# A change to a kernel

A Trainium2 kernel in raw Bass. Each change is traced through the code before it is run; then its result is given, and at the end why.

## The inputs

From the reference program:

~~~python
kernel_name = 'mk_prb_d1_jaxref_r4_c3cc49'
_drawn_inputs = setup_inputs
def setup_inputs(seed: int=0):
    np.random.seed(seed)
    _w = jnp.asarray
    def _L0_attn_setup():
        import jax, jax.numpy as jnp
        import numpy as np
        N_HEAD = 16
        N_EMBED = 512
        N_BLOCK = 512
        THETA = 10000.0
        def _rope_cos_sin(n_head, head_dim):
            freqs = THETA ** (-(jnp.arange(0, head_dim, 2, dtype=jnp.float32) / head_dim))
            t = jnp.arange(n_head, dtype=jnp.float32)
            ang = jnp.outer(t, freqs)
            return (jnp.cos(ang)[None, :, None, :], jnp.sin(ang)[None, :, None, :])
        def _apply_rope(x, cos, sin):
            B, H, T, hd = x.shape
            xp = x.reshape(B, H, T, hd // 2, 2)
            a, b = (xp[..., 0], xp[..., 1])
            out = jnp.stack([a * cos - b * sin, a * sin + b * cos], axis=-1)
            return out.reshape(B, H, T, hd)
        key = jax.random.key(seed)
        ks = jax.random.split(key, 5)
        E = N_EMBED
        x = jax.random.normal(ks[0], (2, 512, E), dtype=jnp.float32)
        s = 1.0 / np.sqrt(E)
        w_attn = jax.random.normal(ks[1], (E, 3 * E), dtype=jnp.float32) * s
        b_attn = jnp.zeros((3 * E,), dtype=jnp.float32)
        w_proj = jax.random.normal(ks[2], (E, E), dtype=jnp.float32) * s
        b_proj = jnp.zeros((E,), dtype=jnp.float32)
        return {'x': x, 'w_attn': w_attn, 'b_attn': b_attn, 'w_proj': w_proj, 'b_proj': b_proj}
    _L0_attn_in = _L0_attn_setup()
    def _L0_ffn_setup():
        import jax, jax.numpy as jnp
        import numpy as np
        TOP_K = 2
        key = jax.random.key(seed)
        k1, k2, k3, k4 = jax.random.split(key, 4)
        B, S, H, I, E = (2, 256, 512, 352, 8)
        hidden_states = jax.random.normal(k1, (B, S, H), dtype=jnp.float32)
        gate_w = jax.random.normal(k2, (E, H), dtype=jnp.float32) * (1.0 / np.sqrt(H))
        w1 = jax.random.normal(k3, (E, 2 * I, H), dtype=jnp.float32) * (1.0 / np.sqrt(H))
        w2 = jax.random.normal(k4, (E, H, I), dtype=jnp.float32) * (1.0 / np.sqrt(I))
        return {'hidden_states': hidden_states, 'gate_w': gate_w, 'w1': w1, 'w2': w2}
    _L0_ffn_in = _L0_ffn_setup()
    _d = {'L0_attn_x': _L0_attn_in['x'], 'L0_attn_w_attn': _L0_attn_in['w_attn'], 'L0_attn_b_attn': _L0_attn_in['b_attn'], 'L0_attn_w_proj': _L0_attn_in['w_proj'], 'L0_attn_b_proj': _L0_attn_in['b_proj'], 'L0_ffn_gate_w': _L0_ffn_in['gate_w'], 'L0_ffn_w1': _L0_ffn_in['w1'], 'L0_ffn_w2': _L0_ffn_in['w2']}
    _x0 = _d['L0_attn_x']
    _d['L0_attn_x'] = jax.random.normal(jax.random.fold_in(jax.random.key(seed), 1), (2, 1024, 512), dtype=_x0.dtype)
    del _x0
    return _d
def setup_inputs(seed=0):
    import zlib
    import numpy as np
    out = dict(_drawn_inputs(seed))
    spreads = {'L0_attn_b_attn': (0.0, 0.8), 'L0_attn_b_proj': (0.0, 0.1)}
    factors = {}
    for name, (base, spread) in spreads.items():
        noise = np.random.default_rng([zlib.crc32(name.encode()), seed]).standard_normal(out[name].shape)
        drawn = base * np.exp(spread * noise) if base else spread * noise
        out[name] = jnp.asarray(drawn.astype(out[name].dtype))
    for name, factor in factors.items():
        out[name] = (out[name] * factor).astype(out[name].dtype)
    return out
~~~

## The kernel

This version passes the check below. Parts that the changes do not touch are left out, as marked.

~~~python
import concourse.bass as bass
from concourse import mybir
import itertools
from contextlib import ExitStack
F32 = mybir.dt.float32
F32R = mybir.dt.float32r
BF16 = mybir.dt.bfloat16
U32 = mybir.dt.uint32
I32 = mybir.dt.int32
ALU = mybir.AluOpType
ACT = mybir.ActivationFunctionType
AX = mybir.AxisListType
P = 128
B, S, D = 2, 1024, 512
T = B * S
H, HD = 16, 32
DK = D // P
CH = 512
NCH = T // CH
TPC = CH // P
NT = T // P
E, I, TOPK = 8, 352, 2
HG = P // HD
NG = H // HG
# ... lines 25 to 28 left out
SLOT_TILES = T * TOPK // P + E - 1
XW = D + 2
PAIR = 2
# ... lines 32 to 34 left out
EARLY = S // P
I_TILES = [(0, 128), (128, 128), (256, 96)]
def as_f32(ap):
    return ap.bitcast(F32)
# ... lines 39 to 47 left out
def project_qkv(nc, keep, scratch, x, w_attn, bias_qk, bias_qk_pair, bias_v, gate_t, rope_cos, rope_sin,
                rope_cos_col, rope_sin_col):
    ctx = ExitStack()
    with ctx:
# ... lines 52 to 57 left out
        turned = [keep["o_t"][:, i, :].rearrange("p (k n) -> p k n", n=D) for i in range(2)]
# ... lines 59 to 99 left out
        RING = 6
# ... lines 101 to 144 left out
        def _(sp):
# ... lines 146 to 152 left out
            def load_w(i):
                lo, hi = parts[i]
                sp.dma_start(w_raw[:, :, lo:hi], w_view[:, :, lo:hi]).then_inc(w_in[i], 16)
# ... lines 156 to 164 left out
            with sp.Fori(0, NCH) as c:
                sp.wait_ge(xn_done, (c + 1) * TPC)
                sp.dma_start(x_raw[:, bass.ds(c * TPC, TPC), 0:D], xn[:]).then_inc(xn_stored, 16)
                sp.wait_ge(v_ones, 1)
                for a in range(TPC):
                    sp.wait_ge(v_ready, c * TPC + (a + 1))
                    sp.dma_start(v_view[:, bass.ds(c * TPC + a, 1), :], st_v[:, a:a + 1].rearrange("p a i h d -> p a (i h d)")).then_inc(v_free[a], 16)
                for i in range(QK_TILES):
                    sp.wait_ge(st_ready, c * QK_TILES + (i + 1 + QK_TILES))
                    sp.dma_start(qk_hi_view[i, :, bass.ds(c * CH, CH)], as_f32(st_hi[:, i % STG, :])).then_inc(st_free[i % STG], 16)
                    sp.dma_start(qk_lo_view[i, :, bass.ds(c * CH, CH)], as_f32(st_lo[:, i % STG, :])).then_inc(st_free[i % STG], 16)
# ... lines 176 to 217 left out
        def _(act):
            act.dma_start(cos_row[:], rope_cos.partition_broadcast(P)).then_inc(rope_in, 16)
            act.dma_start(sin_row[:], rope_sin.partition_broadcast(P)).then_inc(rope_in, 16)
            act.dma_start(gate_raw[:], gate_t.rearrange("(k p) e -> p k e", p=P)).then_inc(gate_in, 16)
            act.dma_start(bias_v_row[:], bias_v.partition_broadcast(P)).then_inc(small_in, 16)
# ... lines 223 to 237 left out
            def qk_high(i):
                lo, hi = parts[1 + i]
                act.wait_ge(sum_done, i + 1)
                nc.scalar.copy(w_hi[:, :, lo:hi], w_raw[:, :, lo:hi]).then_inc(wqk_hi_done, 1)
            def chunk(c):
                first = isinstance(c, int)
# ... lines 244 to 269 left out
        def _(dve):
# ... lines 271 to 275 left out
            def invert(lo, hi, number):
                r, v, t = rstd[:, lo:hi], mean_var[:, lo:hi, 1], newton[:, lo:hi]
                dve.wait_ge(root_done, number)
# ... lines 279 to 283 left out
                dve.wait_ge(rstd_done, number)
# ... lines 285 to 298 left out
            def qk_sum(i):
                w = w_raw[:, :, parts[1 + i][0]:parts[1 + i][1]]
                dve.wait_ge(turn_done, i + 1)
                nc.vector.tensor_tensor(w, w, turned[i], ALU.add).then_inc(sum_done, 1)
            def qk_low(i):
                lo, hi = parts[1 + i]
                dve.wait_ge(wqk_hi_done, i + 1)
                nc.vector.tensor_tensor(w_lo[:, :, lo:hi], w_raw[:, :, lo:hi], as_f32(w_hi[:, :, lo:hi]), ALU.subtract).then_inc(wqk_done, 1)
# ... lines 307 to 314 left out
            nc.vector.tensor_tensor(gate_lo[:], gate_raw[:], as_f32(gate_hi[:]), ALU.subtract).then_inc(wlo_done, 1)
            def link_in_chunk(c, number, ins):
                ins.then_inc(choice, 1)
                dve.wait_ge(choice, c * CHOICE_LINKS + (number + 1))
# ... lines 319 to 355 left out
            def chunk(c):
                first = isinstance(c, int)
# ... lines 358 to 369 left out
                if first:
# ... lines 371 to 373 left out
                    nc.vector.tensor_tensor(bias_rot, bias_rot, bias_tmp, ALU.add).then_inc(bias_done, 1)
# ... lines 375 to 377 left out
                for a in range(TPC):
# ... lines 379 to 382 left out
                    nc.vector.tensor_tensor(st_v[:, a, :, 0:PAIR + 1:PAIR, :], banks[u % RING][:].rearrange(by_pair, h=PAIR, d=HD),
                                            bias_v_row[:].rearrange(by_pair, h=PAIR, d=HD), ALU.add).then_inc(v_ready, 1)
                    if first and a == 0:
                        qk_low(0)
                    if first and a == 1:
                        statistics(2)
                    if first and a == 2:
                        qk_sum(1)
                    if first and a == 3:
# ... lines 392 to 395 left out
                if first:
                    invert(TPC, NT, 2)
                for i in range(QK_TILES):
                    u = U_QK + i
                    dve.wait_ge(hi_done, c * HI + (DK + i + 1))
                    nc.vector.scalar_tensor_tensor(st_lo[:, i % STG, :], banks[u % RING][:], bias_rot[:, i:i + 1],
                                                   as_f32(st_hi[:, i % STG, :]), ALU.add, ALU.subtract).then_inc(st_ready, 1)
                    if first and i == 0:
# ... lines 404 to 409 left out
            with dve.Fori(1, NCH) as c:
                chunk(c)
        @block.tensor
        def _(pe):
# ... lines 414 to 416 left out
            def claim(c, u):
                if u >= RING:
                    sem, per, number = reads[u - RING]
                    pe.wait_ge(sem, c * per + (number + (QK_TILES if sem is st_ready else 0)))
# ... lines 421 to 431 left out
            with pe.Fori(0, NCH) as c:
# ... lines 433 to 464 left out
def route(nc, m, keep, count_banks):
    rank_ps, total_ps = count_banks
    iota_rows = m.sbuf("iota_rows", [P, NT], F32)
    iota_tile = m.sbuf("iota_tile", [1, SLOT_TILES], F32)
    before = m.sbuf("before", [P, P], BF16)
    ones = m.sbuf("ones16", [P, P], BF16)
    mask, both = keep["mask"], keep["both"]
# ... lines 472 to 479 left out
    passed = m.sbuf("passed", [1, SLOT_TILES, E], F32)
    owner = m.sbuf("owner", [1, 2, SLOT_TILES], F32)
# ... lines 482 to 485 left out
    def pool_part(pool):
        nc.gpsimd.iota(iota_rows[:], pattern=[[P, NT]], base=0, channel_multiplier=0,
                       allow_small_or_imprecise_dtypes=True).then_inc(consts, 1)
        nc.gpsimd.iota(iota_tile[:], pattern=[[1, SLOT_TILES]], base=0, channel_multiplier=0,
# ... lines 490 to 496 left out
    def pe_part(pe):
        pe.wait_ge(consts, 4)
        rows = both[:].rearrange("p a e -> p (a e)")
        nc.tensor.matmul(rank_ps[:, 0:NT * E], before[:], rows, start=True, stop=True).then_inc(counted, 1)
        nc.tensor.matmul(total_ps[:, 0:NT * E], ones[:], rows, start=True, stop=True).then_inc(counted, 1)
    def dve_part(dve):
# ... lines 503 to 513 left out
        at, step = 0, 1
        while step < NT:
            now, then = prefix[1 - at], prefix[at]
            link(V.tensor_tensor(now[:, NT // 2:, :], then[:, NT // 2:, :], then[:, NT // 2 - step:NT // 2 - step + NT, :], ALU.add))
            at, step = 1 - at, 2 * step
        upto_tile = prefix[at][:, NT // 2:, :]
        before_tile = prefix[at][:, NT // 2 - 1:NT // 2 - 1 + NT, :]
        link(V.tensor_tensor(over[:], upto_tile[:, NT - 1, :].unsqueeze(2).to_broadcast([P, E, NT]),
                             iota_rows[:].unsqueeze(1).to_broadcast([P, E, NT]), ALU.is_gt))
        link(V.tensor_reduce(tiles[:], over[:], AX.X, ALU.add))
        link(V.tensor_copy(upto[:, 0:1], tiles[:, 0:1]))
        for e in range(1, E):
            link(V.tensor_tensor(upto[:, e:e + 1], upto[:, e - 1:e], tiles[:, e:e + 1], ALU.add))
        link(V.tensor_tensor(base[:], upto[:], tiles[:], ALU.subtract))
        link(V.scalar_tensor_tensor(place[:], base[:].unsqueeze(1).to_broadcast([P, NT, E]), float(P),
                                    before_tile, ALU.mult, ALU.add))
        link(V.tensor_tensor(place[:], rank_ps[:, 0:NT * E].rearrange("p (a e) -> p a e", e=E), place[:], ALU.add))
# ... lines 531 to 533 left out
        link(V.tensor_reduce(slot_f[:].rearrange("p j a -> p (j a)"), picked[:].rearrange("p j a e -> p (j a) e"), AX.X, ALU.add))
        V.tensor_copy(keep["slot"][:], slot_f[:]).then_inc(slots_done, 1)
    def dve_owners(dve):
# ... lines 537 to 542 left out
        link(V.tensor_tensor(passed[:], upto[0:1, :].unsqueeze(1).to_broadcast([1, SLOT_TILES, E]),
                             iota_tile[:].unsqueeze(2).to_broadcast([1, SLOT_TILES, E]), ALU.is_le))
        link(V.tensor_reduce(owner[:, 0, :], passed[:], AX.X, ALU.add))
        link(V.tensor_scalar(owner[:, 1, :], owner[:, 0, :], float(E - 1), None, ALU.min))
        V.tensor_copy(keep["tile_expert"][:], owner[:, 1, :]).then_inc(owners_done, 1)
    return pool_part, pe_part, dve_part, dve_owners, slots_done, owners_done
def experts(nc, keep, scratch, x, b_proj, w1_t, w2_t, out):
    ctx = ExitStack()
    with ctx:
        m = Memory(nc, ctx)
        o_t, tile_expert = keep["o_t"], keep["tile_expert"]
        w1 = m.sbuf("w1", [P, E, DK, 2 * I], F32)
        w2 = m.sbuf("w2", [P, E, len(I_TILES), D], F32)
        wp = keep["w_proj"]
        bp = m.sbuf("bp", [P, D], F32)
        ident = m.sbuf("ident3", [P, P], F32)
        RES = 4
        LATE = NT - EARLY
        res = m.sbuf("res", [P, RES, D], F32)
        rows = m.sbuf("rows", [P, 2, D], F32)
        rows_t = [m.sbuf(f"rows_t{r}", [P, D], F32) for r in range(2)]
        gated = m.sbuf("gated", [P, I], F32)
        hidden = [m.sbuf(f"hidden{r}", [P, I], F32) for r in range(2)]
# ... lines 566 to 573 left out
        bp_in, weights_in = m.sem("bp_in"), [m.sem(f"weights_in{e}") for e in range(E)]
        expert_ready = m.sem("expert_ready")
        res_in = [m.sem(f"res_in{r}") for r in range(RES)]
        biased, proj_full, res_done = m.sem("biased"), m.sem("proj_full"), m.sem("res_done")
        rows_in = [m.sem(f"rows_in{r}") for r in range(2)]
        tag_in = [m.sem(f"tag_in{r}") for r in range(2)]
        acc_started = keep["acc_started"]
        added, stored = m.sem("added"), m.sem("stored")
        carried = m.sem("carried")
        turned, turned_read = m.sem("rows_turned"), m.sem("rows_t_done")
        gu_full, silu_done, hidden_done = m.sem("gu_full"), m.sem("silu_done"), m.sem("hidden_done")
        hid_turned, hid_read = m.sem("hid_turned"), m.sem("hid_t_done")
        y_full, y_read = m.sem("y_full"), m.sem("y_read")
        x_rows = x.rearrange("b (a p) d -> (b a) p d", p=P)
# ... lines 588 to 621 stand in the diff
            sp.wait_ge(stored, 16 * B)
        @block.gpsimd
        def _(pool):
            nc.gpsimd.memset(ident[:], 0.0).then_inc(pool_chain, 1)
            pool.wait_ge(pool_chain, 1)
            nc.gpsimd.affine_select(out=ident[:], in_=ident[:], compare_op=ALU.not_equal, fill=1.0, base=0,
                                    pattern=[[-1, P]], channel_multiplier=1).then_inc(ident_done, 1)
            pool.wait_ge(bp_in, 16)
            for a in range(LATE):
                pool.wait_ge(res_in[a % RES], 16 * (a // RES + 1))
                nc.gpsimd.tensor_tensor(res[:, a % RES, :], res[:, a % RES, :], bp[:], ALU.add).then_inc(biased, 1)
            for e in range(E):
                pool.wait_ge(weights_in[e], 3 * 16)
                pool.sem_inc(expert_ready, 1)
            def load_tag(i, r):
                pool.dma_start(tag[:, r:r + 1, :], in_rows[bass.ds(i, 1), :, D:XW].rearrange("a p d -> p a d")).then_inc(tag_in[r], 16)
            def tile(i, r, half):
                pool.wait_ge(y_read, i + 1)
                if past(i, 1):
                    pool.wait_ge(added, i * 16)
                if past(i, 2):
                    pool.wait_ge(carried, i - 1)
                nc.gpsimd.tensor_tensor(carrier[:, r:r + 1], ident[:, 0:1], ident[:, 0:1], ALU.mult).then_inc(carried, 1)
                pool.indirect_dma_start(out=scratch["acc"], out_offset=bass.IndirectOffsetOnAxis(
                    ap=tag[:, r, 0:1].bitcast(U32), axis=0), in_=y[:, r, :], in_offset=None, compute_op=ALU.add).then_inc(added, 16)
                if not (isinstance(i, int) and i == SLOT_TILES - 1):
                    load_tag(i + 1, 1 - r)
            load_tag(0, 0)
            pool.wait_ge(acc_started, 16 * NT)
            run_tiles(pool, tile)
# ... lines 652 to 658 stand in the diff
                    act.wait_ge(gu_full, 2 * (i - 1))
                nc.scalar.copy(rows_t[r][:], turn_ps[:]).then_inc(turned_read, 1)
            def y_to_sbuf(i, r, half):
                act.wait_ge(y_full, i + 1)
                act.wait_ge(tag_in[r], half * 16 + 16)
                if not early(i):
                    act.wait_ge(added, i * 16 - 16)
                nc.scalar.activation(y[:, r, :], down[r][:], ACT.Copy, scale=tag[:, r, 1:2]).then_inc(y_read, 1)
            def tile(i, r, half):
                if past(i, 2):
                    y_to_sbuf(i - 2, r, half - 1)
                act.wait_ge(gu_full, i * 2 + 1)
                if past(i, 1):
                    act.wait_ge(hidden_done, i)
# ... lines 673 to 687 stand in the diff
        def _(dve):
            for a in range(LATE):
                at = EARLY + a
                dve.wait_ge(proj_full, a + 1)
                dve.wait_ge(biased, a + 1)
                nc.vector.tensor_tensor(o_t[:, :, at * P:(at + 1) * P], gu[a % 2][a // 2 % 2][:].rearrange("p (g t) -> p g t", t=P),
                                        res[:, a % RES, :].rearrange("p (g t) -> p g t", t=P), ALU.add).then_inc(res_done, 1)
            def hidden_to_sbuf(i, r):
                dve.wait_ge(hid_turned, i + 1)
                if not early(i):
                    dve.wait_ge(y_full, i - 1)
                nc.vector.tensor_copy(hidden_t[r][:, 0:2, :], hid_ps[:, 0:2 * P].rearrange("p (k t) -> p k t", t=P))
                nc.vector.tensor_copy(hidden_t[r][0:I - 2 * P, 2, :], hid_ps[0:I - 2 * P, 2 * P:3 * P]).then_inc(hid_read, 1)
            def tile(i, r, half):
                if not (isinstance(i, int) and i == 0):
                    hidden_to_sbuf(i - 1, 1 - r)
                dve.wait_ge(silu_done, i + 1)
                dve.wait_ge(gu_full, i * 2 + 2)
                if not early(i):
                    dve.wait_ge(hid_turned, i - 1)
                nc.vector.tensor_tensor(hidden[r][:], gu[r][1][:, 0:I], gated[:], ALU.mult).then_inc(hidden_done, 1)
            run_tiles(dve, tile)
            hidden_to_sbuf(SLOT_TILES - 1, 0)
        @block.tensor
        def _(pe):
            def turn_rows(i, r, half):
                pe.wait_ge(rows_in[r], (half + 1) * 16)
                if not (isinstance(i, int) and i == 0):
                    pe.wait_ge(turned_read, i)
                for k in range(DK):
                    last = nc.tensor.transpose(turn_ps[:, k * P:(k + 1) * P], rows[:, r, k * P:(k + 1) * P], ident[:])
                last.then_inc(turned, 1)
            def up(i, r, e, j):
                for k in range(DK):
                    last = nc.tensor.matmul(gu[r][j][:, 0:I], rows_t[r][:, k * P:(k + 1) * P],
                                            w1[:, bass.ds(e, 1), k, j * I:(j + 1) * I].rearrange("p o n -> p (o n)"),
                                            start=(k == 0), stop=(k == DK - 1))
                last.then_inc(gu_full, 1)
            def turn_hidden(i, r):
                pe.wait_ge(hidden_done, i + 1)
                if not (isinstance(i, int) and i == 0):
                    pe.wait_ge(hid_read, i)
                for k, (at, n) in enumerate(I_TILES):
                    last = nc.tensor.transpose(hid_ps[0:n, k * P:(k + 1) * P], hidden[r][:, at:at + n], ident[:])
                last.then_inc(hid_turned, 1)
            def down_product(i, r, e):
                pe.wait_ge(hid_read, i + 1)
                if not early(i):
                    pe.wait_ge(y_read, i - 1)
                for k, (at, n) in enumerate(I_TILES):
                    last = nc.tensor.matmul(down[r][:], hidden_t[r][0:n, k, :],
                                            w2[0:n, bass.ds(e, 1), k, :].rearrange("p o n -> p (o n)"),
                                            start=(k == 0), stop=(k == len(I_TILES) - 1))
                last.then_inc(y_full, 1)
            def expert_of(i):
                return pe.value_load(tile_expert[0:1, bass.ds(i, 1)], min_val=0, max_val=E - 1)
            def tile(i, r, half):
                if past(i, 2):
                    before = expert_of(i - 2)
                e = expert_of(i)
                if past(i, 2):
                    down_product(i - 2, r, before)
                pe.wait_ge(turned_read, i + 1)
                if past(i, 2):
                    pe.wait_ge(hidden_done, i - 1)
                else:
                    pe.wait_ge(res_done, LATE)
                pe.wait_ge(expert_ready, e + 1)
                up(i, r, e, 0)
                if past(i, 1):
                    turn_hidden(i - 1, 1 - r)
                if not (isinstance(i, int) and i == SLOT_TILES - 1):
                    turn_rows(i + 1, 1 - r, half if r == 0 else half + 1)
                up(i, r, e, 1)
            pe.wait_ge(ident_done, 1)
            for a in range(LATE):
                at = EARLY + a
                if a >= 4:
                    pe.wait_ge(res_done, a - 3)
                if a == LATE - 1:
                    turn_rows(0, 0, 0)
                for g in range(NG):
                    last = nc.tensor.matmul(gu[a % 2][a // 2 % 2][:], o_t[:, g, at * P:(at + 1) * P], wp[:, g, :],
                                            start=(g == 0), stop=(g == NG - 1))
                last.then_inc(proj_full, 1)
            run_tiles(pe, tile)
            down_product(SLOT_TILES - 2, 1, expert_of(SLOT_TILES - 2))
            turn_hidden(SLOT_TILES - 1, 0)
            down_product(SLOT_TILES - 1, 0, expert_of(SLOT_TILES - 1))
def attend(nc, keep, scratch, x, w_proj, b_proj):
    PAIRS = HG // PAIR
    SETS = B * PAIRS
    ROUNDS = NG * SETS
    TQ = S // P
# ... lines 782 to 787 stand in the diff
    LOW_LAG = 1
    steps = [(c, j) for c in range(NC) for j in range((c + 1) * TPC)]
    NS = len(steps)
    diagonals = [k for k, (c, j) in enumerate(steps) if j >= c * TPC]
    units = [(h, t, c) for h in range(PAIR) for t in range(TQ) for c in range(t // TPC + 1)]
    NU = len(units)
    BATCH = 2
    NB = NS // BATCH
    PER = NU // NB
    RING = 3
# ... lines 798 to 800 left out
    PAGE = HG * S // P
    SLOTS = ROUNDS * NU
    TURN_SLOT = NU - LEAD + TURN_LAG
    def unit_at(slot):
        n, u = divmod(slot + LEAD, NU)
        return (n, u) if n < ROUNDS else None
    def turn_at(slot):
        n, rest = divmod(slot - TURN_SLOT, NU)
        return n if rest == 0 and 0 <= n < ROUNDS else None
# ... lines 810 to 815 left out
    place_of = {what: at for at, what in enumerate(places)}
    ctx = ExitStack()
    with ctx:
        m = Memory(nc, ctx)
        q_st = [m.sbuf(f"q_stack{i}", [P, PAIR, S], F32R) for i in range(SETS)]
        k_st = [m.sbuf(f"k_stack{i}", [P, PAIR, S], F32R) for i in range(SETS)]
        v_st = [m.sbuf(f"v_ones{i}", [P, TQ, PAIR + 1, HD], F32) for i in range(SETS)]
        probs = m.sbuf("probs", [P, PR, PAIR, CH], F32)
# ... lines 824 to 826 left out
        share_rows = m.sbuf("share_rows", [P, S], F32)
        mx = [m.sbuf(f"mx{i}", [P, PAIR, TQ], F32) for i in range(2)]
        mx_far = m.sbuf("mx_far", [P, PAIR, TQ - TPC], F32)
        masked_scores = [m.sbuf(f"masked_scores{r}", [P, CH], F32) for r in range(RING)]
        row_hi = m.sbuf("row_hi", [PAIR * TQ, P], F32R)
        row_lo = m.sbuf("row_lo", [PAIR * TQ, P], F32R)
# ... lines 833 to 836 left out
        o_t = keep["o_t"]
        res = keep["x_rows"][:, 0:EARLY, 0:D]
        bp = m.sbuf("bp_early", [P, D], F32)
# ... lines 840 to 844 left out
        w_proj_in = m.sem("w_proj_in")
# ... lines 846 to 848 left out
        qk_in = [m.sem(f"qk_in{i}") for i in range(SETS)]
        v_in = [m.sem(f"v_in{i}") for i in range(SETS)]
        row_in = m.sem("row_in")
        m_full, m_free = m.sem("m_full"), m.sem("m_free")
        far_done, mx_done, turned = m.sem("mx_far_done"), m.sem("mx_done"), m.sem("mx_turned")
# ... lines 854 to 856 left out
        pv_done = m.sem("pv_done")
# ... lines 858 to 862 left out
        bp_in, res_in, biased = m.sem("bp_early_in"), m.sem("res_early_in"), m.sem("biased_early")
        proj_full, res_done = m.sem("proj_early_full"), m.sem("res_early_done")
        acc_rows = scratch["acc"][0:T, :].rearrange("(a p) (g t) -> a p g t", p=P, t=P)
        QK_LOADS = 6
        OUTS = 2 * PAIR
        def stack_rows(name):
            return scratch[name].rearrange("(r h d) t -> r d h t", r=2, d=HD)
        v_rows = scratch["v"].rearrange("(a p) (i n) -> p a i n", p=P, n=(PAIR + 1) * HD)
        totals_flat = scratch["totals"].rearrange("s h t -> s (h t)").rearrange("s (p k) -> s p k", p=P)
        shares_flat = scratch["shares"].rearrange("s h t -> s (h t)").rearrange("s (p k) -> s p k", p=P)
        route_pool, route_pe, route_dve, route_owners, slots_done, owners_done = route(nc, m, keep, scores_t[0:2])
        block = ctx.enter_context(nc.Block())
        def set_of(n):
            return n % SETS, n // SETS
        def span_of(n):
            i, g = set_of(n)
            return g * B + i // PAIRS
        def stage_of(n, c):
            return (n * NC + c) % STAGES, (n * NC + c) // STAGES
# ... lines 882 to 904 stand in the diff
                for at, row in ((3 * HD, row_hi), (3 * HD + 1, row_lo)):
                    sp.dma_start(as_f32(q_st[i][at:at + 1, :, :].rearrange("o h (i t) -> o (h i) t", t=P)),
                                 as_f32(row[:])).then_inc(row_in, 16)
            def sort_out(n, c):
                i, g = set_of(n)
                b, pair = i // PAIRS, i % PAIRS
                slot, _ = stage_of(n, c)
                sp.wait_ge(staged, n * NC + c + 1)
                for h in range(PAIR):
                    head = pair * PAIR + h
                    sp.dma_start(scratch["totals"][span_of(n), head:head + 1, c * CH:(c + 1) * CH],
                                 stage[slot][(h + 1) * HD:(h + 1) * HD + 1, :]).then_inc(stage_out[slot], 16)
                for h in range(PAIR):
                    head = pair * PAIR + h
                    sp.dma_start(o_t[head * HD:(head + 1) * HD, g, b * S + c * CH:b * S + (c + 1) * CH],
                                 stage[slot][3 * h * HD:(3 * h + 1) * HD, :]).then_inc(stage_out[slot], 16)
# ... lines 921 to 923 left out
                sp.dma_start(totals[:], totals_flat[span]).then_inc(totals_in, 16)
            def store_shares(span):
                sp.wait_ge(shares_done, span + 1)
                sp.dma_start(shares_flat[span], shares[:]).then_inc(shares_out, 16)
            def spread_shares(span):
                sp.wait_ge(shares_out, 16 * (span + 1))
                if span:
                    sp.wait_ge(scaled, span)
# ... lines 932 to 954 stand in the diff
                    spread_shares(n // PAIRS - 1)
                if n % PAIRS == 0 and n:
                    load_totals(n // PAIRS - 1)
                sort_out(n, 0)
                if n + 1 < ROUNDS:
                    rows(n + 1)
                if n % PAIRS == 0 and n:
                    store_shares(n // PAIRS - 1)
            sort_out(ROUNDS - 1, NC - 1)
# ... lines 964 to 966 left out
            for a in range(EARLY):
                sp.wait_ge(res_done, a + 1)
                sp.dma_start(acc_rows[a], o_t[:, :, a * P:(a + 1) * P]).then_inc(keep["acc_started"], 16)
        @block.gpsimd
        def _(pool):
            route_pool(pool)
            nc.gpsimd.iota(keep["x_rows"][:, :, D].bitcast(U32), pattern=[[P, NT]], base=0, channel_multiplier=1).then_inc(numbered, 1)
# ... lines 974 to 986 left out
            for i in range(SETS):
                nc.gpsimd.memset(as_f32(k_st[i][3 * HD:STACK, :, :]), -1.0).then_inc(minus_ones, 1)
            def scatter(number):
                j, a = divmod(number, NT)
                if a == 0:
                    if j:
                        pool.wait_ge(scattered, 16 * j * NT)
                    nc.gpsimd.tensor_copy(keep["x_rows"][:, :, D + 1], keep["weight"][:, j, :]).then_inc(weighted, 1)
                    pool.wait_ge(weighted, j + 1)
                pool.indirect_dma_start(out=scratch["routed"], out_offset=bass.IndirectOffsetOnAxis(
                    ap=keep["slot"][:, j, a:a + 1], axis=0), in_=keep["x_rows"][:, a, :], in_offset=None).then_inc(scattered, 16)
            sent = iter(range(TOPK * NT))
            pool.wait_ge(slots_done, 1)
            def scale_span(span):
                g, b = span // B, span % B
                part = o_t[:, g, b * S:(b + 1) * S]
                pool.wait_ge(share_rows_in, 16 * HG * (span + 1))
                for slot, uses in last_stage_uses(span):
                    pool.wait_ge(stage_out[slot], 16 * OUTS * uses)
                nc.gpsimd.tensor_tensor(part, part, share_rows[:], ALU.mult).then_inc(scaled, 1)
            for n in range(ROUNDS):
                for k in range(NS):
# ... lines 1009 to 1015 stand in the diff
                        pool.wait_ge(exp_done, (n * NS + k + 1) * PAIR)
# ... lines 1017 to 1023 stand in the diff
                        if a == 0:
                            pool.wait_ge(bp_in, 16)
                            pool.wait_ge(res_in, 16)
                        nc.gpsimd.tensor_tensor(res[:, a, :], res[:, a, :], bp[:], ALU.add).then_inc(biased, 1)
            assert next(sent, None) is None
            scale_span(SPANS - 1)
            pool.wait_ge(scattered, 16 * TOPK * NT)
            pool.wait_ge(scaled, SPANS)
        @block.scalar
        def _(act):
            def row_high(n):
                act.wait_ge(turned, n + 1)
                if n:
                    act.wait_ge(row_in, n * 32)
                nc.scalar.copy(row_hi[:], mb[place_of["turn", n, 0] % RING][0:PAIR * TQ, 0:P]).then_inc(row_hi_done, 1)
            def stage_bank(n, c):
                slot, uses = stage_of(n, c)
                act.wait_ge(pv_done, n * NS + (c + 1) * (c + 2) // 2 * TPC)
# ... lines 1042 to 1050 stand in the diff
                    for h in range(PAIR):
                        e = PAIR * step + h
                        act.wait_ge(st_full, e + 1)
                        if h == 0 and step >= PR:
                            act.wait_ge(pv_done, step - PR + 1)
# ... lines 1056 to 1061 stand in the diff
                        stage_bank(n, 0)
            stage_bank(ROUNDS - 1, NC - 1)
            act.wait_ge(w_proj_in, 16)
        @block.vector
        def _(dve):
            def unit(n, u):
                h, t, c = units[u]
                w = min(CH, (t + 1) * P - c * CH)
                bank = place_of["unit", n, u] % RING
# ... lines 1071 to 1073 left out
                if t // TPC == c:
                    nc.vector.tensor_tensor_reduce(out=masked_scores[bank][:, 0:w], in0=scores, in1=mask_m[:, CH - w:CH],
                                                   scale=1.0, scalar=NEG, op0=ALU.add, op1=ALU.max,
# ... lines 1077 to 1079 left out
            def join(n):
                dve.wait_ge(m_free, (n + 1) * NU)
                far = mx[n % 2][:, :, TPC:TQ]
                nc.vector.tensor_tensor(far, far, mx_far[:], ALU.max).then_inc(mx_done, 1)
            def row_low(n):
                dve.wait_ge(row_hi_done, n + 1)
                nc.vector.tensor_tensor(row_lo[:], mb[place_of["turn", n, 0] % RING][0:PAIR * TQ, 0:P], as_f32(row_hi[:]),
# ... lines 1087 to 1104 left out
            for n in range(ROUNDS):
                for u in range(NU):
                    ahead(n * NU + u)
                    if u == (NB - 1) * PER - 1 and n % PAIRS == 0 and n:
                        share(n // PAIRS - 1)
                if n == 1:
                    route_owners(dve)
            for a in range(EARLY):
                dve.wait_ge(proj_full, a + 1)
                dve.wait_ge(biased, a + 1)
                nc.vector.tensor_tensor(o_t[:, :, a * P:(a + 1) * P], proj_banks[a % len(proj_banks)][:].rearrange("p (g t) -> p g t", t=P),
                                        res[:, a, :].rearrange("p (g t) -> p g t", t=P), ALU.add).then_inc(res_done, 1)
# ... lines 1117 to 1119 left out
        def _(pe):
            def claim(at):
                if at < RING:
                    return
                what, n, u = places[at - RING]
# ... lines 1125 to 1128 left out
            def unit(n, u):
                h, t, c = units[u]
                i, g = set_of(n)
                w = min(CH, (t + 1) * P - c * CH)
                at = place_of["unit", n, u]
                if u == 0:
                    pe.wait_ge(qk_in[i], (g + 1) * 16 * QK_LOADS)
                claim(at)
                nc.tensor.matmul(mb[at % RING][:, 0:w], q_st[i][0:3 * HD, h, t * P:(t + 1) * P],
                                 k_st[i][0:3 * HD, h, c * CH:c * CH + w], start=True, stop=True).then_inc(m_full, 1)
            def turn(n):
                at = place_of["turn", n, 0]
                pe.wait_ge(mx_done, n + 1)
                claim(at)
                nc.tensor.transpose(mb[at % RING][0:PAIR * TQ, 0:P], mx[n % 2][:].rearrange("p h i -> p (h i)"), ident[:]).then_inc(turned, 1)
            def scores(n, k, h):
                c, j = steps[k]
                i, _ = set_of(n)
# ... lines 1147 to 1149 left out
                e = PAIR * (n * NS + k) + h
# ... lines 1151 to 1155 left out
                last = nc.tensor.matmul(out[:, 0:w], k_st[i][0:STACK, h, j * P:(j + 1) * P],
                                        q_st[i][0:STACK, h, t0:t0 + w], start=True, stop=not diag)
# ... lines 1158 to 1160 left out
            def values(n, k):
                c, j = steps[k]
                i, g = set_of(n)
                w = min(CH, (c + 1) * CH - j * P)
                if k == 0:
                    pe.wait_ge(v_in[i], (g + 1) * 16)
# ... lines 1167 to 1170 left out
                else:
                    pe.wait_ge(exp_done, (n * NS + k + 1) * PAIR)
                for h in range(PAIR):
                    last = nc.tensor.matmul(o_acc[c][2 * HD * h:2 * HD * (h + 1), CH - w:CH], v_st[i][:, j, h:h + 2, :].rearrange("p o d -> p (o d)"),
                                            probs[:, k % PR, h, 0:w], start=(j == 0), stop=(j == (c + 1) * TPC - 1))
                last.then_inc(pv_done, 1)
# ... lines 1177 to 1185 left out
            pe.wait_ge(minus_ones, SETS)
            pe.wait_ge(slots_done, 1)
            for k in range(BATCH):
                for h in range(PAIR):
                    scores(0, k, h)
            for n in range(ROUNDS):
                for s in range(NB):
                    for x in range(BATCH * PAIR):
                        k, h = (s + 1) * BATCH + x // PAIR, x % PAIR
                        if k < NS:
                            scores(n, k, h)
                        elif n + 1 < ROUNDS:
                            scores(n + 1, k - NS, h)
# ... lines 1199 to 1201 left out
            pe.wait_ge(w_proj_in, 16)
            pe.wait_ge(scaled, SPANS - 1)
            pe.wait_ge(exp_done, ROUNDS * NS * PAIR)
            pe.wait_ge(m_free, ROUNDS * NU)
            pe.wait_ge(row_lo_done, ROUNDS)
            for a in range(EARLY):
                if a >= len(proj_banks):
                    pe.wait_ge(res_done, a - len(proj_banks) + 1)
                for g in range(NG):
                    last = nc.tensor.matmul(proj_banks[a % len(proj_banks)][:], o_t[:, g, a * P:(a + 1) * P], keep["w_proj"][:, g, :],
                                            start=(g == 0), stop=(g == NG - 1))
                last.then_inc(proj_full, 1)
def attention_and_experts(nc, x, w_attn, bias_qk, bias_qk_pair, bias_v, w_proj, b_proj, gate_t, w1_t, w2_t,
                          rope_cos, rope_sin, rope_cos_col, rope_sin_col, out):
    scratch = {
        "qk_hi": nc.dram_tensor("qk_hi", [2 * D, T], F32).ap(),
        "qk_lo": nc.dram_tensor("qk_lo", [2 * D, T], F32).ap(),
        "v": nc.dram_tensor("v_all", [T, VW], F32).ap(),
        "routed": nc.dram_tensor("routed", [CLEAR_TILES * P, XW], F32).ap(),
        "acc": nc.dram_tensor("acc", [T + P, D], F32).ap(),
        "totals": nc.dram_tensor("totals_all", [NG * B, HG, S], F32).ap(),
        "shares": nc.dram_tensor("shares_all", [NG * B, HG, S], F32).ap(),
    }
    ctx = ExitStack()
    with ctx:
        m = Memory(nc, ctx)
        keep = {
            "o_t": m.sbuf("o_t", [P, NG, T], F32),
            "w_proj": m.sbuf("w_proj", [P, NG, D], F32),
            "slot": m.sbuf("slot", [P, TOPK, NT], U32),
            "weight": m.sbuf("weight", [P, TOPK, NT], F32),
            "tile_expert": m.sbuf("tile_expert", [1, SLOT_TILES], I32),
            "acc_started": m.sem("acc_started"),
        }
        with ExitStack() as until_attended:
            m = Memory(nc, until_attended)
            keep["x_rows"] = m.sbuf("x_rows", [P, NT, XW], F32)
            keep["mask"] = m.sbuf("mask", [P, TOPK, NT, E], F32)
            keep["both"] = m.sbuf("both", [P, NT, E], BF16)
            project_qkv(nc, keep, scratch, x, w_attn, bias_qk, bias_qk_pair, bias_v, gate_t, rope_cos, rope_sin,
                        rope_cos_col, rope_sin_col)
            attend(nc, keep, scratch, x, w_proj, b_proj)
        experts(nc, keep, scratch, x, b_proj, w1_t, w2_t, out)
def kernel(L0_attn_x, L0_attn_w_attn, L0_attn_b_attn, L0_attn_w_proj, L0_attn_b_proj, L0_ffn_gate_w, L0_ffn_w1, L0_ffn_w2):
# ... lines 1246 to 1248 left out
    half = HD // 2
    freqs = np.float32(10000.0) ** (-(np.arange(0, HD, 2, dtype=np.float32) / np.float32(HD)))
    angle = np.outer(np.arange(H, dtype=np.float32), freqs).astype(np.float32)
    cos = np.repeat(np.cos(angle).reshape(-1), 2).astype(np.float32)
    sin = (np.repeat(np.sin(angle).reshape(-1), 2) * np.tile([-1.0, 1.0], H * half)).astype(np.float32)
# ... lines 1254 to 1258 left out
    laid_out = {
        "x": L0_attn_x, "w_attn": L0_attn_w_attn, "bias_qk": columns(b_qk), "bias_qk_pair": columns(pair),
        "bias_v": b[2 * D:], "w_proj": L0_attn_w_proj, "b_proj": L0_attn_b_proj,
        "gate_t": np.asarray(L0_ffn_gate_w).T, "w1_t": np.asarray(L0_ffn_w1).transpose(0, 2, 1),
        "w2_t": np.asarray(L0_ffn_w2).transpose(0, 2, 1), "rope_cos": cos, "rope_sin": sin,
# ... lines 1264 to 1275 left out
~~~

## The check

Each version is built for the chip and then run in the instruction-level simulator with its race detector on. The run must end, and the outputs must be finite and agree with the reference within bounds. A version can fail by a data race, a semaphore race, a deadlock, NaN or inf, wrong values, a read of memory that it has not written, or a refusal by the build. The simulator fills memory that was never written with NaN and refuses most reads of bytes that still belong to an earlier tile.

## Change 1, to the kernel above

~~~diff
--- before.py
+++ after.py
@@ -588,34 +588,26 @@
         in_rows = scratch["routed"].rearrange("(a p) d -> a p d", p=P)
         acc_rows = scratch["acc"][0:T, :].rearrange("(a p) (g t) -> a p g t", p=P, t=P)
         block = ctx.enter_context(nc.Block())
-        def run_tiles(engine, tile, start=0):
-            for i in range(start, 4):
+        def run_tiles(engine, tile, tail=1):
+            for i in range(4):
                 tile(i, i % 2, i // 2)
-            with engine.Fori(2, (SLOT_TILES - 1) // 2) as pairs:
+            with engine.Fori(2, (SLOT_TILES - tail) // 2) as pairs:
                 tile(pairs * 2, 0, pairs)
                 tile(pairs * 2 + 1, 1, pairs)
-            tile(SLOT_TILES - 1, 0, (SLOT_TILES - 1) // 2)
+            for i in range(SLOT_TILES - tail, SLOT_TILES):
+                tile(i, i % 2, i // 2)
         def past(i, least):
             return not isinstance(i, int) or i >= least
         def early(i):
             return isinstance(i, int) and i < 2
         @block.sync
         def _(sp):
-            def tile(i, r, half):
-                if not early(i):
-                    sp.wait_ge(turned, i - 1)
-                sp.dma_start(rows[:, r:r + 1, :], in_rows[bass.ds(i, 1), :, 0:D].rearrange("a p d -> p a d")).then_inc(rows_in[r], 16)
-            tile(0, 0, 0)
-            tile(1, 1, 0)
-            for a in range(LATE + RES - 1):
-                if a < LATE:
-                    sp.dma_start(res[:, a % RES, :], x_rows[EARLY + a]).then_inc(res_in[a % RES], 16)
-                if a >= RES - 1:
-                    done = a - (RES - 1)
-                    at = EARLY + done
-                    sp.wait_ge(res_done, done + 1)
-                    sp.dma_start(acc_rows[at], o_t[:, :, at * P:(at + 1) * P]).then_inc(acc_started, 16)
-            run_tiles(sp, tile, 2)
+            for e in range(E):
+                if e:
+                    sp.wait_ge(res_done, min(2 * e, LATE))
+                sp.dma_start(w1[:, e], w1_t[e].rearrange("(k p) n -> p k n", p=P)).then_inc(weights_in[e], 16)
+                sp.dma_start(w2[:, e, 0:2, :], w2_t[e, 0:2 * P, :].rearrange("(k p) n -> p k n", p=P)).then_inc(weights_in[e], 16)
+                sp.dma_start(w2[0:I - 2 * P, e, 2, :], w2_t[e, 2 * P:I, :]).then_inc(weights_in[e], 16)
             sp.wait_ge(added, 16 * SLOT_TILES)
             for b in range(B):
                 sp.dma_start(out[b], scratch["acc"][b * S:(b + 1) * S, :]).then_inc(stored, 16)
@@ -652,7 +644,10 @@
             pool.wait_ge(added, 16 * SLOT_TILES)
         @block.scalar
         def _(act):
-            act.dma_start(bp[:], b_proj.partition_broadcast(P)).then_inc(bp_in, 16)
+            def load_rows(i, r):
+                act.dma_start(rows[:, r:r + 1, :], in_rows[bass.ds(i, 1), :, 0:D].rearrange("a p d -> p a d")).then_inc(rows_in[r], 16)
+            def load_res(a):
+                act.dma_start(res[:, a % RES, :], x_rows[EARLY + a]).then_inc(res_in[a % RES], 16)
             def rows_to_sbuf(i, r):
                 act.wait_ge(turned, i + 1)
                 if not early(i):
@@ -673,15 +668,23 @@
                 nc.scalar.activation(gated[:], gu[r][0][:, 0:I], ACT.Silu).then_inc(silu_done, 1)
                 if not (isinstance(i, int) and i == SLOT_TILES - 1):
                     rows_to_sbuf(i + 1, 1 - r)
-            for e in range(E):
-                if e:
-                    act.wait_ge(res_done, min(3 * e - 1, LATE))
-                if e == E // 2:
+                if not (isinstance(i, int) and i + 3 >= SLOT_TILES):
+                    load_rows(i + 3, 1 - r)
+            act.dma_start(bp[:], b_proj.partition_broadcast(P)).then_inc(bp_in, 16)
+            for a in range(RES):
+                load_res(a)
+            load_rows(0, 0)
+            load_rows(1, 1)
+            for a in range(LATE):
+                if a == LATE - 1:
                     rows_to_sbuf(0, 0)
-                act.dma_start(w1[:, e], w1_t[e].rearrange("(k p) n -> p k n", p=P)).then_inc(weights_in[e], 16)
-                act.dma_start(w2[:, e, 0:2, :], w2_t[e, 0:2 * P, :].rearrange("(k p) n -> p k n", p=P)).then_inc(weights_in[e], 16)
-                act.dma_start(w2[0:I - 2 * P, e, 2, :], w2_t[e, 2 * P:I, :]).then_inc(weights_in[e], 16)
-            run_tiles(act, tile)
+                    load_rows(2, 0)
+                at = EARLY + a
+                act.wait_ge(res_done, a + 1)
+                act.dma_start(acc_rows[at], o_t[:, :, at * P:(at + 1) * P]).then_inc(acc_started, 16)
+                if a + RES < LATE:
+                    load_res(a + RES)
+            run_tiles(act, tile, 3)
             y_to_sbuf(SLOT_TILES - 2, 1, (SLOT_TILES - 2) // 2)
             y_to_sbuf(SLOT_TILES - 1, 0, (SLOT_TILES - 1) // 2)
         @block.vector
@@ -782,6 +785,7 @@
     NC = S // CH
     STACK = 3 * HD + 2
     HIGH_STEP = 8
+    FIRST_LOAD = 4
     SENT_PER_ROUND = 5
     LEAD = 36
     TURN_LAG = 2
@@ -882,23 +886,22 @@
         def last_stage_uses(span):
             last = PAIRS * (span + 1) * NC
             return [(slot, (last - 1 - slot) // STAGES + 1) for slot in range(STAGES)]
+        def set_heads(n):
+            i, g = set_of(n)
+            first = g * HG + i % PAIRS * PAIR
+            return i, i // PAIRS, slice(first, first + PAIR)
+        def load_part(queue, n, part, number):
+            i, b, heads = set_heads(n)
+            stack, r, (hi0, hi1, lo) = ((q_st[i], 0, (0, 2, 1)), (k_st[i], 1, (0, 1, 2)))[part]
+            at, name = ((hi0, "qk_hi"), (lo, "qk_lo"), (hi1, "qk_hi"))[number]
+            queue.dma_start(as_f32(stack[at * HD:(at + 1) * HD, :, :]),
+                            stack_rows(name)[r, :, heads, b * S:(b + 1) * S]).then_inc(qk_in[i], 16)
+        def load_v(queue, n):
+            i, b, heads = set_heads(n)
+            queue.dma_start(v_st[i][:].rearrange("p a h d -> p a (h d)"),
+                            v_rows[:, b * TQ:(b + 1) * TQ, heads.start // PAIR, :]).then_inc(v_in[i], 16)
         @block.sync
         def _(sp):
-            def set_heads(n):
-                i, g = set_of(n)
-                first = g * HG + i % PAIRS * PAIR
-                return i, i // PAIRS, slice(first, first + PAIR)
-            def load_qk(n):
-                i, b, heads = set_heads(n)
-                toks = slice(b * S, (b + 1) * S)
-                for part, r, (hi0, hi1, lo) in ((q_st[i], 0, (0, 2, 1)), (k_st[i], 1, (0, 1, 2))):
-                    for at, name in ((hi0, "qk_hi"), (lo, "qk_lo"), (hi1, "qk_hi")):
-                        sp.dma_start(as_f32(part[at * HD:(at + 1) * HD, :, :]),
-                                     stack_rows(name)[r, :, heads, toks]).then_inc(qk_in[i], 16)
-            def load_v(n):
-                i, b, heads = set_heads(n)
-                sp.dma_start(v_st[i][:].rearrange("p a h d -> p a (h d)"),
-                             v_rows[:, b * TQ:(b + 1) * TQ, heads.start // PAIR, :]).then_inc(v_in[i], 16)
             def rows(n):
                 i, _ = set_of(n)
                 sp.wait_ge(row_lo_done, n + 1)
@@ -932,23 +935,15 @@
                 for h in range(HG):
                     sp.dma_start(share_rows[h * HD:(h + 1) * HD, :],
                                  scratch["shares"][span, h, :].partition_broadcast(HD)).then_inc(share_rows_in, 16)
-            load_qk(0)
-            load_qk(1)
-            load_v(0)
-            load_v(1)
-            load_qk(2)
+            for n in range(SETS - 1):
+                for number in range(3):
+                    load_part(sp, n, 1, number)
             rows(0)
-            load_v(2)
             for n in range(ROUNDS):
                 if n == ROUNDS // 2 - 1:
                     sp.wait_ge(scattered, 16 * TOPK * NT)
                     sp.dma_start(bp[:], b_proj.partition_broadcast(P)).then_inc(bp_in, 16)
                     sp.dma_start(res, x[0].rearrange("(a p) d -> p a d", p=P)).then_inc(res_in, 16)
-                if n + SETS - 1 < ROUNDS:
-                    if n:
-                        sp.wait_ge(pv_done, n * NS)
-                    load_qk(n + SETS - 1)
-                    load_v(n + SETS - 1)
                 if n:
                     sort_out(n - 1, NC - 1)
                 if n % PAIRS == 1 and n > PAIRS:
@@ -1009,7 +1004,7 @@
                     if n == 0:
                         pool.wait_ge(exp_done, (k + 1) * PAIR)
                         scatter(next(sent))
-                    elif k == TPC:
+                    elif k == TPC and n % PAIRS == 0:
                         for number in itertools.islice(sent, SENT_PER_ROUND):
                             scatter(number)
                     if n and k in diagonals:
@@ -1017,7 +1012,7 @@
                         p = probs[:, k % PR, :, 0:P]
                         nc.gpsimd.affine_select(out=p, in_=p, compare_op=ALU.is_ge, fill=0.0, base=0,
                                                 pattern=[[0, PAIR], [1, P]], channel_multiplier=-1).then_inc(masked, 1)
-                    if k == TPC - 1 and n % PAIRS == 1 and n > PAIRS:
+                    if k == TPC + 1 and n % PAIRS == 1 and n > PAIRS:
                         scale_span(n // PAIRS - 1)
                     if k == TPC and n >= ROUNDS - EARLY:
                         a = n - (ROUNDS - EARLY)
@@ -1042,9 +1037,21 @@
                 if uses:
                     act.wait_ge(stage_out[slot], 16 * OUTS * uses)
                 nc.scalar.copy(stage[slot][:], o_acc[c][:]).then_inc(staged, 1)
+            def load_piece(n, piece):
+                if piece < 6:
+                    load_part(act, n, piece % 2, piece // 2)
+                else:
+                    load_v(act, n)
+            for n in range(SETS - 1):
+                for number in range(3):
+                    load_part(act, n, 0, number)
+                if n:
+                    load_v(act, n - 1)
+            load_v(act, SETS - 2)
             row_high(0)
-            act.dma_start(keep["w_proj"][:], w_proj.rearrange("(g p) d -> p g d", p=P)).then_inc(w_proj_in, 16)
             for n in range(ROUNDS):
+                if n == SETS:
+                    act.dma_start(keep["w_proj"][:], w_proj.rearrange("(g p) d -> p g d", p=P)).then_inc(w_proj_in, 16)
                 for k, (c, j) in enumerate(steps):
                     w = min(CH, (c + 1) * CH - j * P)
                     step = n * NS + k
@@ -1056,6 +1063,10 @@
                         nc.scalar.activation(probs[:, k % PR, h, 0:w], scores_t[e % RING][:, 0:w], ACT.Exp).then_inc(exp_done, 1)
                     if k == HIGH_STEP and n + 1 < ROUNDS:
                         row_high(n + 1)
+                    if FIRST_LOAD <= k < FIRST_LOAD + 7 and n + SETS - 1 < ROUNDS:
+                        if k == FIRST_LOAD and n:
+                            act.wait_ge(pv_done, n * NS)
+                        load_piece(n + SETS - 1, k - FIRST_LOAD)
                     if k == 2 * BATCH - 1 and n:
                         stage_bank(n - 1, NC - 1)
                     if k == TPC + 2 * BATCH - 1:
~~~

### Trace

1. Hunks in order.
 - `run_tiles` takes `tail` instead of `start`.
 - SP in `experts` now loads w1/w2 (`weights_in`). ACT takes the rows, res and bp loads and the acc stores (`rows_in`, `res_in`, `bp_in`, `acc_started`).
 - ACT tile gains `load_rows(i + 3, 1 - r)`. Its prelude is rewritten.
 - `attend` adds `FIRST_LOAD = 4`, `set_heads`, `load_part` and `load_v` (`qk_in`, `v_in`).
 - SP keeps only the first three rounds' k loads. It loses `wait_ge(pv_done, n * NS)`.
 - Pool: later scatters run only when `n % PAIRS == 0`, and `scale_span` moves from k = 3 to k = 5.
 - ACT: q and v prelude loads, seven load pieces per round, and w_proj moved to n = 4.

2. Constants. P=128, T=2048, NT=16, E=8, SLOT_TILES=32+7=39. EARLY=LATE=8, RES=4. HG=4, NG=4, PAIR=2, PAIRS=2, SETS=4, ROUNDS=16. NC=2, TPC=4, so NS=4+8=12. NU=24, NB=6.

3. `run_tiles`. With tail 1, tiles 0..3 are followed by pairs 2..18 (tiles 4..37) and tile 38, as before. With tail 3, pairs 2..17 (4..35) are followed by 36, 37, 38 with r = 0, 1, 0 and half = 18, 18, 19. The ACT epilogue then handles y of 37 and 38. All engines see 39 tiles.

4. Can `load_rows(i + 3, 1 - r)` overwrite rows not yet transposed? Tile i loads slot (i+1)%2, which held tile i+1. Just before it, `rows_to_sbuf(i + 1, 1 - r)` waits `turned >= i + 2`. Trips: tile 0 loads 3 after turned 2, tile 20 loads 23 after turned 22, and tile 35 loads 38 after turned 37. Tiles 36..38 load nothing. Tile 2 is loaded after `rows_to_sbuf(0, 0)`, which waits turned 1. PE waits on `rows_in[r]` at (half+1)*16, and each slot has only one load in flight. The `turned` wait closes it.

5. Late rows. ACT waits `res_done >= a + 1`, stores acc_rows[8+a], then loads res a+4 into slot a%4, which DVE has just finished reading. At a = 7, `rows_to_sbuf(0, 0)` needs turned 1. PE gives that after res_done 4 and rows_in[0] 16, both available. Stores: 8 early plus 8 late reach 16*16 for Pool's `acc_started` wait. No cycle here.

6. Weights on SP wait for res_done 2, 4, 6, 8, 8, 8, 8. DVE produces res_done from PE and Pool work that needs no expert weight. Each `weights_in[e]` gets three DMAs and Pool waits for all 48. That holds.

7. The q/k/v loads. Prelude per set 0..2: three k parts on SP and three q parts on ACT, giving 96 on `qk_in[i]`, which is what `(g + 1) * 16 * QK_LOADS` asks at g = 0. In rounds 0..12, pieces 0..6 run at k = 4..10: six parts (number 0..2 for q and k) and one v. v of 0, 1, 2 comes from the ACT prelude. Counts match.

8. Is set (n+3)%4 = (n-1)%4 free at k = 4 of round n? ACT waits `pv_done >= n * NS`, and `stage_bank(n - 1, NC - 1)` at k = 3 already waited for (n-1)*12+12. Unit (n+3, 0) comes at slot 24(n+3)-36, midway through round n+1, so PE needs these loads only after ACT has issued them.

9. SP lost its pv_done wait: is `rows(n + 1)`, writing q_st rows 96 and 97, still ordered after round n-3's scores? SP first runs `sort_out(n - 1, NC - 1)`, which waits staged 2n, and ACT stages that only after pv_done n*12. The order survives through `staged`.

10. Scatter distribution. `sent` holds TOPK*NT = 32 items. Round 0 issues one per k: 12. The old branch `elif k == TPC` issued 5 in each of rounds 1, 2, 3, 4: 17, 22, 27, 32. The new branch needs `n % PAIRS == 0`, so the fives fall in rounds 2, 4, 6 and 8: 17, 22, 27, 32. The last five are issued in round 8 at k = 4.

11. Who waits for all of them? SP, at the top of its round `ROUNDS // 2 - 1` = 7: `sp.wait_ge(scattered, 16 * TOPK * NT)`, that is 512. By the end of Pool's round 7 the semaphore has at most 27*16 = 432. The printed increments of `scattered` come only from `scatter`, one 16 each, and the waits `16 * j * NT` fit that count. SP thus stands until Pool reaches round 8, k = 4.

12. Does Pool reach round 8 without SP? In Pool's round 7 at k = 5, n % 2 == 1 and n > 2, so it calls `scale_span(7 // 2 - 1)` = `scale_span(2)`. That waits `share_rows_in >= 16 * HG * 3` = 192. The increments come from `spread_shares`, 4 DMAs of 16 = 64 per span. SP calls it with span 0 in round 3, span 1 in round 5, and span 2 in round 7, after the `scattered` wait in the same iteration. At the block the count is at most 128. Pool runs its instructions in order, so the scatters of round 8 lie behind this wait.

13. The cycle: SP round 7 waits for scattered 512; Pool's last five scatters wait behind share_rows_in 192; that needs SP's `spread_shares(2)`, behind SP's own wait. Could another queue supply either? No printed ACT line raises `share_rows_in` or `scattered`. A second cycle lies behind it: `rows(8)` is issued in SP round 7, and round 8's exps on which Pool waits need those rows (PE's row wait is in omitted lines, so this one is not relied on). In the old code scatters ended in round 4, before SP's round 7, which is why its wait was harmless.

14. Does an earlier fault intervene? `scale_span` at k = 5 in rounds 3 and 5 finds spans 0 and 1 already sent by SP, whose wait comes only at 7. Scatter 16, first of j = 1, comes at n = 2 and waits scattered 256 = 16*16: 12 in round 0 plus the first 4 of round 2, all issued earlier. w_proj at n = 4 (16 on w_proj_in) is awaited by PE only after the rounds. Nothing stops earlier.

15. Weighing: the moved loads and the experts' rewrite hold by the waits in steps 4 to 9. The scatter spacing puts the last five scatters past a wait that gates them, on every schedule. The forecast is a hang in attention round 7, between SP and Pool.

Verdict before the run: it deadlocks (chance of passing: 2 in 100).

### Result

The version deadlocked.

~~~text
DeadlockException: Deadlock detected!
simulate(): machine quiescent with 33 timeline(s) still parked — deadlock:
  core 0 I-1218: parked on SemWait { wait: SyncWait { sync_type: semaphore, id: 153, ant_name: Some("scattered"), wait_mode: sem_ge_imm, wait_value: Some(512), wait_reg: None }, receive_overhead_ns: 0 }
  core 0 I-1679: parked on SemWait { wait: SyncWait { sync_type: semaphore, id: 188, ant_name: Some("share_rows_in"), wait_mode: sem_ge_imm, wait_value: Some(192), wait_reg: None }, receive_overhead_ns: 8 }
  core 0 I-2497: parked on SemWait { wait: SyncWait { sync_type: semaphore, id: 177, ant_name: Some("st_full"), wait_mode: sem_ge_imm, wait_value: Some(193), wait_reg: None }, receive_overhead_ns: 4 }
  core 0 I-3640: parked on SemWait { wait: SyncWait { sync_type: semaphore, id: 170, ant_name: Some("m_full"), wait_mode: sem_ge_imm, wait_value: Some(225), wait_reg: None }, receive_overhead_ns: 7 }
[cut]
~~~

## Trying a fix

Steps 10 to 13 already found this. `scattered` 512 is SP's wait at the top of round 7, and `share_rows_in` 192 is Pool's in `scale_span(2)`. The skipped odd rounds set it off; three even rounds, 2, 4 and 6, must carry the remaining 20 scatters.

~~~diff
--- before.py
+++ after.py
@@ -787,5 +787,5 @@
     HIGH_STEP = 8
     FIRST_LOAD = 4
-    SENT_PER_ROUND = 5
+    SENT_PER_ROUND = 7
     LEAD = 36
     TURN_LAG = 2
~~~

The totals issued become 12, 19, 26 and 32, so Pool issues the last scatter in round 6, ahead of `scale_span(2)` and of SP's wait. Scatter 16 still follows the first sixteen, so its wait for 256 can pass, and `islice` stops at 32. The remaining risk is a fault in the moved loads or in the experts' phase that this deadlock hid; the printed waits and counts there hold. Chance of passing: 85 in 100.

The patched version passed the check.

The pass confirms that the patch cures the cycle: all 32 scatters are issued by round 6, with the odd rounds still free. It gives up the groups of five for 7, 7 and 6. "must carry" is too strong: a later place for SP's wait is another possible mend. The moved loads passed only as part of the whole, and the patched version was not run on a chip.

## Why change 1 failed

Each engine takes its stream in order, so a wait can pass only if the increments that it needs do not depend, directly or through other engines, on work that stands behind that wait in its own stream. Before the change the groups of five ended in round 4, ahead of Pool's `scale_span(2)`, which protected SP's wait. The wait itself is needed, because the load into `x_rows` must follow the scatters that read it. A chip would hang too (not run).

The trace in hindsight. The forecast was right, by the right cause, and step 12 decided it. The result bears out the cycle of steps 11 to 13. Step 13's second cycle rested on omitted PE lines; `st_full` 193 (2 * 8 * 12 + 1) agrees with it, but does not prove it: Pool's missing masks of round 7 could park PE at the same place. Two details were loose and do not bear on the hang: the load of `bp` was on ACT before the change too (step 1), and SP runs no tiles after it (step 3). In the patched version SP's wait stays in round 7 and is met by scatters that Pool issues by its round 6. The moved loads and the rewritten experts, traced in steps 3 to 9, stand unchanged there.

To carry over. When work is spread over later rounds of one engine's loop, recount the round in which its semaphore reaches the count of each wait on it. Then check whether that engine must first pass a wait that depends, directly or through other engines, on what the waiting engine issues only afterwards.
